# A change to a kernel

A Trainium2 kernel in raw Bass. Each change is traced through the code before it is run; then its result is given, and at the end why.

## The inputs

From the reference program:

~~~python
kernel_name = 'mk_seq_postln_d1_jaxref_r4_b56138'
_drawn_inputs = setup_inputs
def setup_inputs(seed: int=0):
    np.random.seed(seed)
    _w = jnp.asarray
    def _L0_attn_setup():
        import jax, jax.numpy as jnp
        import numpy as np
        import math
        D_MODEL = 512
        NUM_HEADS = 16
        HEAD_DIM = D_MODEL // NUM_HEADS
        key = jax.random.key(seed)
        k_x, k_wqkv, k_bqkv, k_wo, k_bo = jax.random.split(key, 5)
        B, S = (2, 512)
        scale = 1.0 / math.sqrt(D_MODEL)
        return {'x': jax.random.normal(k_x, (B, S, D_MODEL), dtype=jnp.float32), 'w_qkv': jax.random.normal(k_wqkv, (3 * D_MODEL, D_MODEL), dtype=jnp.float32) * scale, 'b_qkv': jax.random.normal(k_bqkv, (3 * D_MODEL,), dtype=jnp.float32) * 0.01, 'w_out': jax.random.normal(k_wo, (D_MODEL, D_MODEL), dtype=jnp.float32) * scale, 'b_out': jax.random.normal(k_bo, (D_MODEL,), dtype=jnp.float32) * 0.01}
    _L0_attn_in = _L0_attn_setup()
    def _L0_ffn_setup():
        import jax, jax.numpy as jnp
        import numpy as np
        ZERO_POINT = 128.0
        def _dequant(wq, scale):
            return (wq.astype(jnp.float32) - ZERO_POINT) * scale[:, None]
        key = jax.random.key(seed)
        ks = jax.random.split(key, 7)
        H, I = (512, 2048)
        B, S = (2, 512)
        hidden_state = jax.random.normal(ks[0], (B, S, H), dtype=jnp.float32)
        gate_w = jax.random.randint(ks[1], (I, H), 0, 64, dtype=jnp.int32)
        up_w = jax.random.randint(ks[2], (I, H), 0, 64, dtype=jnp.int32)
        down_w = jax.random.randint(ks[3], (H, I), 0, 64, dtype=jnp.int32)
        gate_scale = jax.random.uniform(ks[4], (I,), dtype=jnp.float32) * 0.02
        up_scale = jax.random.uniform(ks[5], (I,), dtype=jnp.float32) * 0.02
        down_scale = jax.random.uniform(ks[6], (H,), dtype=jnp.float32) * 0.02
        return {'hidden_state': hidden_state, 'gate_w': gate_w, 'gate_scale': gate_scale, 'up_w': up_w, 'up_scale': up_scale, 'down_w': down_w, 'down_scale': down_scale}
    _L0_ffn_in = _L0_ffn_setup()
    _d = {'L0_attn_x': _L0_attn_in['x'], 'L0_attn_w_qkv': _L0_attn_in['w_qkv'], 'L0_attn_b_qkv': _L0_attn_in['b_qkv'], 'L0_attn_w_out': _L0_attn_in['w_out'], 'L0_attn_b_out': _L0_attn_in['b_out'], 'L0_ffn_gate_w': _L0_ffn_in['gate_w'], 'L0_ffn_gate_scale': _L0_ffn_in['gate_scale'], 'L0_ffn_up_w': _L0_ffn_in['up_w'], 'L0_ffn_up_scale': _L0_ffn_in['up_scale'], 'L0_ffn_down_w': _L0_ffn_in['down_w'], 'L0_ffn_down_scale': _L0_ffn_in['down_scale']}
    _x0 = _d['L0_attn_x']
    _d['L0_attn_x'] = jax.random.normal(jax.random.fold_in(jax.random.key(seed), 1), (4, 512, 512), dtype=_x0.dtype)
    del _x0
    return _d
def setup_inputs(seed=0):
    import zlib
    import numpy as np
    out = dict(_drawn_inputs(seed))
    spreads = {}
    factors = {}
    for name, (base, spread) in spreads.items():
        noise = np.random.default_rng([zlib.crc32(name.encode()), seed]).standard_normal(out[name].shape)
        drawn = base * np.exp(spread * noise) if base else spread * noise
        out[name] = jnp.asarray(drawn.astype(out[name].dtype))
    for name, factor in factors.items():
        out[name] = (out[name] * factor).astype(out[name].dtype)
    return out
~~~

## The kernel

This version passes the check below. Parts that the changes do not touch are left out, as marked.

~~~python
import concourse.bass as bass
from concourse import mybir
from contextlib import ExitStack
from itertools import chain
def postln_block_kernel(nc: bass.Bass, x, w_qkv, b_qkv, w_out, b_out, gate_w, gate_scale, up_w, up_scale,
                        down_w, down_scale, out):
    F32, F32R, I32, U32 = mybir.dt.float32, mybir.dt.float32r, mybir.dt.int32, mybir.dt.uint32
    BF16 = mybir.dt.bfloat16
    ALU, ACT = mybir.AluOpType, mybir.ActivationFunctionType
    P = 128
    B, S, D = x.shape
    HD = 32
    H = D // HD
    I = gate_w.shape[0]
    ND = D // P
    NT = S // P
    NI = I // P
    HG = P // HD
    NG = H // HG
    NE = 3 * D
    QH = NT // 2
    GROUPS = B * NG
    SCALE = float(HD) ** -0.5
    EPS = 1e-5
    ZERO_POINT = 128.0
    EXACT = 257
    FLOOR = -3.0e38
    TPR = 4
    STEPS = 16
    SCORE_STEPS = {0: (0, (2,)), 3: (0, (3,)), 8: (1, (0, 1))}
    PER_GROUP = len(SCORE_STEPS)
    MAX_STEPS = {0: (0, 2, (0, 1, 2, 3)), 3: (0, 3, (0, 1)), 4: (0, 3, (2, 3)),
                 8: (1, 0, (0, 1, 2, 3)), 9: (1, 1, (0, 1)), 10: (1, 1, (2, 3))}
    EXP_STEPS = {1: (0, 2, (0, 1)), 2: (0, 2, (2, 3)), 4: (0, 3, (0, 1)), 5: (0, 3, (2, 3)),
                 9: (1, 0, (0, 1)), 10: (1, 0, (2, 3)), 11: (1, 1, (0, 1)), 13: (1, 1, (2, 3))}
    def tasks_of(hf):
        pairs = [(hf, kb, heads, (QH * hf, QH * hf + 1)) for kb in range(QH * hf + 1) for heads in ((0, 1), (2, 3))]
        return pairs + [(hf, QH * hf + 1, tuple(range(HG)), (QH * hf + 1,))]
    TASKS = tasks_of(0) + tasks_of(1)
    BLOCKS = len(TASKS)
    TASK_STEPS = [0, 0, 2, 8, 8, 10, 10, 12, 12, 15]
    PRODUCTS = [(0, 1), (2,), (3, 4), (5, 6), (7, 8), (9,)]
    PRODUCT_STEPS = [8, 8, 12, 12, STEPS, STEPS]
    INVERSE_STEP = 15
    SLOTS = 6
    X_STEPS = [4, 4, 6, 6]
    W_TILES = [(kind, n) for n in range(2) for kind in "qk"] + [("v", t) for t in range(NT)] + [
        (kind, n) for n in range(2, NG) for kind in "qk"] + [("o", n) for n in range(ND)]
    NW = len(W_TILES)
    W_STEPS = {(0, 4): 8, (0, 7): 9, (1, 2): 12, (1, 4): 10, (1, 7): 11, (1, 9): 13, (1, 13): 14, (2, 2): 15}
    W_ORDER = list(range(8)) + [W_STEPS[at] for at in sorted(W_STEPS)]
    def w_tile(kind, n):
        return W_TILES.index((kind, n))
    def w_row(i):
        kind, n = W_TILES[i]
        return "qkvo".index(kind) * D + n * P
    MM = 3 * ND
    LAST = B - 1
    EVEN = [8, 0, 0, 4, 0, 4, 8, 0, 6, 0, 6, 0, 6, 0, 0, 6]
# ... lines 60 to 72 left out
        before = [("o", b - 1, t) for t in range(QH, NT)] if b > 0 else []
# ... lines 74 to 80 left out
    def tasks_at(s):
        return [i for i in range(BLOCKS) if TASK_STEPS[i] == s]
    def products_at(s):
        return [m for m in range(len(PRODUCTS)) if PRODUCT_STEPS[m] == s]
    def x_at(G, s):
        return [t for t in range(NT) if X_STEPS[t] == s] if G % NG == 2 else []
    FILLING = [filling(G) for G in range(GROUPS)]
    ENDED = {}
# ... lines 89 to 92 left out
    WORK = 3
    PLACE = {}
    class Banks:
        def __init__(self):
            self.uses, self.ended, self.busy, self.now = [0] * WORK, list(range(-WORK, 0)), {}, 0
        def start(self, job):
            free = [i for i in range(WORK) if i not in self.busy.values()]
            i = min(free, key=lambda n: self.ended[n])
            PLACE[job] = (i, self.uses[i])
            self.uses[i] += 1
            self.busy[job] = i
        def end(self, job):
            self.now += 1
            self.ended[self.busy.pop(job)] = self.now
        def whole(self, *jobs):
            for job in jobs:
                self.start(job)
                self.end(job)
        def part(self, jobs, done, count):
            for n in range(done, done + count):
                if n % MM == 0:
                    self.start(jobs[n // MM])
                if n % MM == MM - 1:
                    self.end(jobs[n // MM])
# ... lines 117 to 135 left out
    y1_dram = nc.dram_tensor("y1_scratch", (B * S, D), F32, kind="Internal").ap()
    gate_short = nc.dram_tensor("gate_short", (I, D), BF16, kind="Internal").ap()
    up_short = nc.dram_tensor("up_short", (I, D), BF16, kind="Internal").ap()
    down_short = nc.dram_tensor("down_short", (D, I), BF16, kind="Internal").ap()
# ... lines 140 to 145 left out
    gate_v = gate_w.rearrange("(i p) d -> i p d", p=P)
    up_v = up_w.rearrange("(i p) d -> i p d", p=P)
    down_v = down_w.rearrange("(t p) (r c) -> r t p c", p=P, c=TPR * P)
    FIRST_PIECES = [("g", 0), ("u", 0), ("g", 1), ("u", 1)] + [("d", 0, t) for t in range(ND)]
    def pieces_at(i):
        r, t = i // TPR + 1, i % TPR
        return ([("g", i + 2), ("u", i + 2)] if i + 2 < NI else []) + [("d", r, t) if r < NI // TPR else ("y", t)]
    PIECES = FIRST_PIECES + [p for i in range(NI) for p in pieces_at(i)]
    WEIGHTS = [p for p in PIECES if p[0] != "y"]
    INTS = 2
    HIDS = NT
    SHIFTS = 2
    CHUNKS = NI // TPR
    TURNS = list(range(9)) + [("y", 0)] + list(range(9, 12)) + [("y", 2)] + list(range(12, NI))
    LOADS = len(scan_v) * B
    PER_SCAN = 2
    SCAN_FIRST = 2
    SCAN_AT = [(SCAN_FIRST, 10), (SCAN_FIRST, 14)] + [(SCAN_FIRST + n, s) for n in range(1, LOADS) for s in (6, 14)]
    def of_batch(view, b):
        return view[bass.ds(b, 1)].rearrange("o p t d -> (o p) t d")
    ctx = ExitStack()
    with ctx:
        def sb(name, shape, dt=F32, where=ctx):
            return where.enter_context(nc.sbuf_tensor(name, shape, dt))
        def sem(name):
            return ctx.enter_context(nc.semaphore(name))
# ... lines 172 to 184 left out
        minus_zero = sb("minus_zero", [P, 1])
# ... lines 186 to 212 left out
        P_WIDTH = [(qb + 1) * P for qb in range(NT)]
# ... lines 214 to 227 left out
        w_int = sb("w_int", [P, INTS, D], I32, ffn)
# ... lines 229 to 231 left out
        SPARE = D - 2 * NI
# ... lines 233 to 238 left out
        w_shift = sb("w_shift", [P, SHIFTS, D], F32, ffn)
# ... lines 240 to 246 left out
        exact_weights, wide_weights = (gateT, upT, downT), (gateT_wide, upT_wide, downT_wide)
        bank = [ctx.enter_context(nc.psum_tensor(f"bank{i}", [P, 512], F32)) for i in range(8)]
# ... lines 249 to 266 left out
        score_full = [sem(f"score_full{j}") for j in range(HG)]
# ... lines 268 to 287 left out
        fw_loaded = [sem(f"fw_loaded{i}") for i in range(INTS)]
        fw_shifted = sem("fw_shifted")
        short_ready = [sem(f"short_ready{r}") for r in range(CHUNKS)]
        staged = [[sem(f"staged_{kind}{r}") for r in range(CHUNKS)] for kind in "gud"]
        piece_full = sem("piece_full")
        fw_placed = sem("fw_placed")
# ... lines 294 to 314 left out
        def wait_alone(eng, sem, value):
            value = eng.to_reg(value) if not isinstance(value, int) else value
            eng.wait_ge(consts_ready, 1)
            eng.wait_ge(sem, value)
        def turns_of(ahead):
            return TURNS if ahead else list(range(NI))
        def piece_place(piece, weights):
            gateT, upT, downT = weights
            kind, n = piece[:2]
            if kind == "g":
                return gateT[:, :, n * P:(n + 1) * P]
            if kind == "u":
                return upT[:, :, n * P:(n + 1) * P]
            if kind == "d":
                return downT[:, TPR * n:TPR * (n + 1), piece[2] * P:(piece[2] + 1) * P]
            return yT_next[:, n, :].rearrange("p (t q) -> p t q", t=NT)
        def full_by(n, weights):
            return n + 1 if weights is wide_weights else sum(piece[0] == "y" for piece in PIECES[:n + 1])
        def piece_evicted(piece):
            if piece[0] == "y":
                return yT_kept, piece[1] + 1
            return fw_placed, WEIGHTS.index(piece) + 1
        def wait_full(eng, *job):
            i, n = PLACE[job]
            eng.wait_ge(work_full[i], n + 1)
        def wait_drained(eng, *job):
            i, n = PLACE[job]
            eng.wait_ge(work_drained[i], n + 1)
        def bank_of(*job):
            return work[PLACE[job][0]]
        def drained_of(*job):
            return work_drained[PLACE[job][0]]
        def evict_task(eng, G, i, copy):
            wait_full(eng, "t", G, i)
            copy(probsT[:, (G * BLOCKS + i) % SLOTS, :], bank_of("t", G, i)[:, :]).then_inc(drained_of("t", G, i), 1)
        def residual(b):
            return scan_buf if b == LAST else z_tok
        block = ctx.enter_context(nc.Block())
        @block.sync
        def _(sp):
            def load_w(i):
                kind, n = W_TILES[i]
                src = w_out[n * P:(n + 1) * P, :] if kind == "o" else w_qkv[w_row(i):w_row(i) + P, :]
                sp.dma_start(w_stage[:, i, :], src).then_inc(w_loaded[i], 16)
            def load_x(t):
                sp.dma_start(x_tok[:, t, :], x_v[0][:, t, :]).then_inc(x_first[t], 16)
# ... lines 361 to 375 left out
            def load_x_ahead(b):
                for t in range(NT):
                    wait_full(sp, "x", b - 1, t)
                if b < B:
                    sp.dma_start(x_tok[:, :, :], x_v[b]).then_inc(x_loaded, 16)
                else:
                    sp.wait_ge(y1_stored, 16 * NT)
                    sp.dma_start(x_tok[:, :, :], y1_v[0]).then_inc(x_loaded, 16)
            load_x_ahead(1)
            def store_y1(b):
                for t in range(NT):
                    sp.wait_ge(y1_done, b * NT + t + 1)
                    sp.dma_start(y1_v[b][:, t, :], z_tok[:, t, :]).then_inc(y1_stored, 16)
            def load_scan(n):
                if n == 0:
                    wait_full(sp, "w", NW - 1)
                else:
                    sp.wait_ge(scanned, n * PER_SCAN)
                sp.dma_start(scan_buf[:, :, :].bitcast(I32),
                             scan_v[n % len(scan_v)][n // len(scan_v)]).then_inc(scan_loaded, 16)
            def load_piece(m):
                kind, n = WEIGHTS[m][:2]
                if m >= INTS:
                    sp.wait_ge(fw_shifted, m - INTS + 1)
                src = gate_v[n] if kind == "g" else up_v[n] if kind == "u" else down_v[n, WEIGHTS[m][2]]
                sp.dma_start(w_int[:, m % INTS, :], src).then_inc(fw_loaded[m % INTS], 16)
            def load_short(r):
                sp.wait_ge(short_ready[r], 48)
                rows = slice(r * TPR * P, (r + 1) * TPR * P)
                for c in range(ND):
                    cols = slice(c * P, (c + 1) * P)
                    sp.dma_start(stage[r][:, 0, c, :], gate_short[rows, cols], transpose=True).then_inc(staged[0][r], 16)
                for c in range(ND):
                    cols = slice(c * P, (c + 1) * P)
                    sp.dma_start(stage[r][:, 1, c, :], up_short[rows, cols], transpose=True).then_inc(staged[1][r], 16)
                for t in range(TPR):
                    cols = slice((r * TPR + t) * P, (r * TPR + t + 1) * P)
                    sp.dma_start(stage[r][:, 2, t, :], down_short[:, cols], transpose=True).then_inc(staged[2][r], 16)
            for G in range(GROUPS):
                b, g = divmod(G, NG)
                if SCAN_FIRST <= G < SCAN_FIRST + LOADS:
                    load_scan(G - SCAN_FIRST)
                if g == 2 and b == LAST:
                    sp.wait_ge(scanned, LOADS * PER_SCAN)
                    sp.dma_start(scan_buf[:, :, :], x_v[b]).then_inc(z_loaded, 16)
                if g == 2 and b + 2 <= B:
                    load_x_ahead(b + 2)
                if g == 3 and b > 0:
                    store_y1(b - 1)
                    if b < LAST:
                        sp.wait_ge(y1_stored, b * (16 * NT))
                        sp.dma_start(z_tok[:, :, :], x_v[b]).then_inc(z_loaded, 16)
            wait_full(sp, "o", LAST - 1, NT - 1)
            load_short(0)
            load_short(1)
            for j in range(HG):
                sp.wait_ge(score_full[j], GROUPS * PER_GROUP)
            with nc.allow_non_contiguous_dma(reason="a scale per partition"):
                sp.dma_start(g_scale[:, :], gate_scale.rearrange("(c p) -> p c", p=P)).then_inc(scales_loaded, 16)
                sp.dma_start(u_scale[:, :], up_scale.rearrange("(c p) -> p c", p=P)).then_inc(scales_loaded, 16)
            sp.dma_start(d_scale[:, :], down_scale.partition_broadcast(P)).then_inc(scales_loaded, 16)
            for t in range(NT):
                wait_full(sp, "x", B, t)
            sp.dma_start(x_tok[:, :, :], y1_v[1]).then_inc(y_loaded, 16)
            for m in range(INTS):
                load_piece(m)
            for t in range(NT):
                wait_drained(sp, "o", B - 1, t)
            load_short(2)
            for m in range(INTS, len(WEIGHTS)):
                if m == INTS + len(FIRST_PIECES) + 6:
                    for t in range(TPR):
                        sp.wait_ge(*piece_evicted(("g", t)))
                        sp.wait_ge(*piece_evicted(("u", t)))
                        sp.wait_ge(*piece_evicted(("d", 0, t)))
                    load_short(3)
                load_piece(m)
            store_y1(B - 1)
            sp.wait_ge(y1_stored, 16 * B * NT)
            sp.dma_start(z_tok[:, :, :], y1_v[0]).then_inc(r_loaded, 16)
            def store_out(b):
                for t in range(NT):
                    wait_alone(sp, out_done, b * NT + t + 1)
                    sp.dma_start(of_batch(out_v, b)[:, t, :], z_tok[:, t, :]).then_inc(out_stored, 16)
            def ffn_batch(b, ahead):
                if ahead:
                    wait_alone(sp, yT_kept, b * ND)
                    sp.dma_start(x_tok[:, :, :], of_batch(y1_v, b + 1)).then_inc(y_loaded, 16)
                store_out(b - 1)
                wait_alone(sp, out_stored, b * (16 * NT))
                sp.dma_start(z_tok[:, :, :], of_batch(y1_v, b)).then_inc(r_loaded, 16)
# ... lines 467 to 472 left out
        def _(pool):
# ... lines 474 to 476 left out
            nc.gpsimd.memset(minus_zero[:, :], -ZERO_POINT)
            nc.gpsimd.memset(half_power[:, :], -0.5).then_inc(pool_step, 1)
            pool.wait_ge(pool_step, 1)
            nc.gpsimd.affine_select(out=ident[:, :], in_=ident[:, :], compare_op=ALU.not_equal, fill=1.0, base=0,
                                    pattern=[[-1, P]], channel_multiplier=1)
            nc.gpsimd.affine_select(out=causal[:, S - P:S], in_=causal[:, S - P:S], compare_op=ALU.is_ge, fill=FLOOR,
                                    base=0, pattern=[[-1, P]], channel_multiplier=1).then_inc(consts_ready, 1)
            def root(b, var, rstd):
                pool.wait_ge(var, b + 1)
                nc.gpsimd.tensor_tensor(ln_rstd[:, :], ln_var[:, :], half_power[:, :], ALU.pow).then_inc(rstd, 1)
            def apply_norm(b, t):
                if t == 0:
                    root(b, var_done, rstd_done)
                    wait_alone(pool, rstd_done, b + 1)
                nc.gpsimd.tensor_scalar(z_tok[:, t, :], z_tok[:, t, :], ln_mv[:, t, 0:1], ln_rstd[:, t:t + 1],
                                        ALU.subtract, ALU.mult).then_inc(y1_done, 1)
            def att_lo(G):
                b, g = divmod(G, NG)
                pool.wait_ge(att_hi_done, G + 1)
                nc.gpsimd.tensor_tensor(attT_lo[b % 2][:, g, :], attT[:, :], attT_hi[b % 2][:, g, :].bitcast(F32),
                                        ALU.subtract).then_inc(att_ready, 1)
            def widen_inverse(G):
                wait_alone(pool, inv_done, 2 * (G + 1))
                nc.gpsimd.tensor_copy(inv_wide[:, :, :, :], inv_sum[:, :, :].unsqueeze(3).broadcast_to(
                    (P, NT, HG, HD))).then_inc(inv_widened, 1)
            def add_bias(b):
                pool.wait_ge(bias_o_loaded, 16)
                pool.wait_ge(z_loaded, b * 16 + 16)
                for t in range(NT):
                    last = nc.gpsimd.tensor_tensor(residual(b)[:, t, :], residual(b)[:, t, :], bias_o[:, :], ALU.add)
                last.then_inc(res_ready, 1)
            def shorten(n):
                r, kind = divmod(n, 3)
                part = slice(r * TPR * P, (r + 1) * TPR * P)
                if kind == 0:
                    nc.gpsimd.dma_start(gate_short[part, :], gate_w[part, :]).then_inc(short_ready[r], 16)
                if kind == 1:
                    nc.gpsimd.dma_start(up_short[part, :], up_w[part, :]).then_inc(short_ready[r], 16)
                if kind == 2:
                    nc.gpsimd.dma_start(down_short[:, part], down_w[:, part]).then_inc(short_ready[r], 16)
            def choose_path():
                pool.wait_ge(scan_rows_done, 1)
                nc.gpsimd.tensor_reduce(scan_top[:, :], scan_rows[:, :], mybir.AxisListType.XYZWC, ALU.max).then_inc(scan_top_done, 1)
                pool.wait_ge(scan_top_done, 1)
                nc.gpsimd.tensor_scalar(wide_flag[:, :], scan_top[:, :], 0.0, None, ALU.is_gt).then_inc(scan_done, 1)
            for G in range(GROUPS):
                b, g = divmod(G, NG)
# ... lines 524 to 530 left out
                if g == 2 and b > 0:
                    for t in range(NT):
                        apply_norm(b - 1, t)
                if g == 0 and b > 0:
                    add_bias(b - 1)
            add_bias(LAST)
            att_lo(GROUPS - 1)
            for t in range(NT):
                apply_norm(B - 1, t)
            with pool.Fori(0, B - 1) as b:
                root(b, var2_done, rstd2_done)
            for t in range(NT):
                pool.wait_ge(var2_done, B + t)
                nc.gpsimd.tensor_tensor(ln_rstd[:, t:t + 1], ln_var[:, t:t + 1], half_power[:, t:t + 1],
                                        ALU.pow).then_inc(rstd2_done, 1)
        @block.scalar
        def _(act):
            act.wait_ge(consts_ready, 1)
            nc.scalar.activation(ln_rstd[:, :], half_power[:, :], ACT.Exp).then_inc(act_warm, 1)
            def w_hi(i):
                wait_full(act, "w", i)
                nc.scalar.activation(wT_hi[:, :, w_row(i):w_row(i) + P],
                                     bank_of("w", i)[:, :].rearrange("p (c e) -> p c e", c=ND),
                                     ACT.Copy).then_inc(w_hi_done, 1)
            def x_hi(b, t):
                wait_full(act, "x", b, t)
                nc.scalar.activation(xT_hi[:, :, t * P:(t + 1) * P],
                                     bank_of("x", b, t)[:, :].rearrange("p (c q) -> p c q", c=ND),
                                     ACT.Copy).then_inc(x_hi_done, 1)
            def exponential(G, qb, j):
                act.wait_ge(max_done, (G * NT + qb) * HG + j + 1)
                nc.scalar.activation(probs[qb][:, j, :], probs[qb][:, j, :], ACT.Exp, bias=neg_max[:, qb, j:j + 1],
                                     scale=-1.0, accum_out=row_sum[:, qb, j:j + 1]).then_inc(exp_done, 1)
            def keep_inverse(G):
                wait_full(act, "r", G)
                if G > 0:
                    act.wait_ge(att_ready, G)
                nc.scalar.activation(attT[:, :], bank_of("r", G)[:, :], ACT.Copy).then_inc(drained_of("r", G), 1)
            def att_hi(G):
                b, g = divmod(G, NG)
                act.wait_ge(normed, G + 1)
                nc.scalar.activation(attT_hi[b % 2][:, g, :], attT[:, :], ACT.Copy).then_inc(att_hi_done, 1)
            def scan(n):
                act.wait_ge(scan_loaded, (n // PER_SCAN + 1) * 16)
                w = NT // PER_SCAN
                t = n % PER_SCAN * w
                rows = scan_buf[:, t:t + w, :].rearrange("p t d -> p (t d)")
                nc.scalar.activation(rows, rows.bitcast(U32), ACT.Relu, bias=minus_exact[:, 0:1],
                                     accum_out=scan_sums[:, n:n + 1]).then_inc(scanned, 1)
# ... lines 580 to 614 left out
            att_hi(GROUPS - 1)
            def widen_piece(piece):
                kind = "gud".index(piece[0])
                if kind == 2:
                    r, t = piece[1:]
                    act.wait_ge(staged[kind][r], 16 * TPR)
                    nc.scalar.activation(downT[:, r * TPR + t, :], stage[r][:, kind, t, :], ACT.Identity,
                                         bias=minus_zero[:, 0:1]).then_inc(piece_evicted(piece)[0], 1)
                else:
                    r, t = divmod(piece[1], TPR)
                    act.wait_ge(staged[kind][r], 16 * ND)
                    nc.scalar.activation(piece_place(piece, exact_weights), stage[r][:, kind, :, t * P:(t + 1) * P],
                                         ACT.Identity, bias=minus_zero[:, 0:1]).then_inc(piece_evicted(piece)[0], 1)
            def evict_piece(n, weights):
                if weights is exact_weights and PIECES[n][0] != "y":
                    widen_piece(PIECES[n])
                    return
                act.wait_ge(piece_full, full_by(n, weights))
                nc.scalar.activation(piece_place(PIECES[n], weights),
                                     piece_bank[n % 2][:, :].rearrange("p (c e) -> p c e", c=TPR),
                                     ACT.Copy).then_inc(piece_evicted(PIECES[n])[0], 1)
            def gate_out(b, i, bank):
                act.wait_ge(gate_full, b * NI + i + 1)
                nc.scalar.activation(silu[:, i % 2, :], bank[:, :], ACT.Silu,
                                     scale=g_scale[:, i:i + 1]).then_inc(silu_done, 1)
            def hidden_hi(b, i):
                act.wait_ge(hid_done, b * NI + i + 1)
                nc.scalar.activation(hid_hi[:, i % HIDS, :], hid[:, i % 2, :], ACT.Copy).then_inc(hid_hi_done, 1)
            def y_hi(b):
                act.wait_ge(up_full, (b + 1) * NI)
                for c in range(ND):
                    act.wait_ge(yT_kept, b * ND + c + 1)
                    nc.scalar.activation(xT_hi[:, c, :], yT_next[:, c, :], ACT.Copy).then_inc(yT_hi_done, 1)
            def first_batch(weights):
                for n in range(len(FIRST_PIECES)):
                    if n == 0:
                        wait_full(act, "k", GROUPS - 1)
                    if FIRST_PIECES[n] == ("d", 0, 0):
                        wait_full(act, "o", B - 1, NT - 1)
                        act.wait_ge(res_ready, B)
                    evict_piece(n, weights)
                act.wait_ge(scales_loaded, 48)
                n = len(FIRST_PIECES)
                for i in range(NI):
                    gate_out(0, i, gate_acc[0])
                    hidden_hi(0, i)
                    for m in range(len(pieces_at(i))):
                        evict_piece(n + m, weights)
                    n += len(pieces_at(i))
            act.wait_ge(scan_done, 1)
            wide = act.value_load(wide_flag[0:1, 0:1], min_val=0, max_val=1)
            with act.If(wide < 1):
                first_batch(exact_weights)
            with act.If(wide > 0):
                first_batch(wide_weights)
            y_hi(0)
            def ffn_batch(b, ahead):
                turns = turns_of(ahead)
                for n, i in enumerate(turns):
                    if isinstance(i, tuple):
                        for c in (i[1], i[1] + 1):
                            act.wait_ge(yT_full, (b - 1) * ND + c + 1)
                            nc.scalar.activation(yT_next[:, c, :], (gate_acc, up_acc)[c % 2][n % 2][:, :],
                                                 ACT.Copy).then_inc(yT_kept, 1)
                    else:
                        gate_out(b, i, gate_acc[n % 2])
                        hidden_hi(b, i)
                if ahead:
                    y_hi(b)
# ... lines 684 to 687 left out
        def _(dve):
            nc.vector.memset(ln_stat[:, :, :], 0.0)
            nc.vector.memset(ln_mv[:, :, :], 0.0).then_inc(d_done, 1)
            dve.wait_ge(consts_ready, 1)
            def w_lo(i):
                dve.wait_ge(w_hi_done, W_ORDER.index(i) + 1)
                cols = slice(w_row(i), w_row(i) + P)
                nc.vector.tensor_tensor(wT_lo[:, :, cols], bank_of("w", i)[:, :].rearrange("p (c e) -> p c e", c=ND),
                                        wT_hi[:, :, cols].bitcast(F32), ALU.subtract).then_inc(drained_of("w", i), 1)
            def x_lo(b, t):
                dve.wait_ge(x_hi_done, b * NT + t + 1)
                tok = slice(t * P, (t + 1) * P)
                nc.vector.tensor_tensor(xT_lo[:, :, tok], bank_of("x", b, t)[:, :].rearrange("p (c q) -> p c q", c=ND),
                                        xT_hi[:, :, tok].bitcast(F32), ALU.subtract).then_inc(drained_of("x", b, t), 1)
            def queries_or_keys(kind, G):
                wait_full(dve, kind, G)
                chunk = "qk".index(kind) * NG + G % NG
                nc.vector.tensor_scalar((q_sb, k_sb)["qk".index(kind)][G % 2][:, :], bank_of(kind, G)[:, :],
                                        bias_qk[:, chunk:chunk + 1], None, ALU.add).then_inc(drained_of(kind, G), 1)
            def values(b, t):
                wait_full(dve, "v", b, t)
                nc.vector.tensor_tensor(v_tok[b % 2][:, t, :], bank_of("v", b, t)[:, :], bias_v[:, :],
                                        ALU.add).then_inc(drained_of("v", b, t), 1)
            def tile_max(G, qb, j):
                w = P_WIDTH[qb]
                first = P_WIDTH[0] if qb == 1 else 0
                dve.wait_ge(score_full[j], G * PER_GROUP + max(qb - 1, 0) + 1)
                nc.vector.tensor_tensor_reduce(
                    out=probs[qb][:, j, :], in0=score[j][:, first:first + w], in1=causal[:, S - w:S], scale=-SCALE, scalar=-FLOOR,
                    op0=ALU.add, op1=ALU.min, accum_out=neg_max[:, qb, j:j + 1]).then_inc(max_done, 1)
            def inverse_sum(G, hf):
                qbs = slice(QH * hf, QH * (hf + 1))
                dve.wait_ge(exp_done, (G * NT + QH * (hf + 1)) * HG)
                nc.vector.reciprocal(inv_sum[:, qbs, :], row_sum[:, qbs, :]).then_inc(inv_done, 1)
            def normalise(G):
                wait_drained(dve, "r", G)
                dve.wait_ge(pv_full, G + 1)
                nc.vector.tensor_tensor(attT[:, :], pv_acc[:, :], attT[:, :], ALU.mult).then_inc(normed, 1)
            def statistics(b, t, stat, mv):
                nc.vector.bn_stats(ln_stat[:, t, :], z_tok[:, t, :]).then_inc(stat, 1)
                wait_alone(dve, stat, b * NT + t + 1)
                nc.vector.bn_aggr(ln_mv[:, t, :], ln_stat[:, t, :]).then_inc(mv, 1)
            def variance(b, mv, var):
                dve.wait_ge(mv, (b + 1) * NT)
                nc.vector.tensor_scalar(ln_var[:, :], ln_mv[:, :, 1], EPS, None, ALU.add).then_inc(var, 1)
            def apply_norm(b, t, rstd, done):
                dve.wait_ge(rstd, b + 1)
                nc.vector.tensor_scalar(z_tok[:, t, :], z_tok[:, t, :], ln_mv[:, t, 0:1], ln_rstd[:, t:t + 1],
                                        ALU.subtract, ALU.mult).then_inc(done, 1)
            def outputs(b, t):
                wait_full(dve, "o", b, t)
                if t == 0:
                    dve.wait_ge(res_ready, b + 1)
                    if b == LAST:
                        dve.wait_ge(y1_stored, 16 * b * NT)
                nc.vector.tensor_tensor(z_tok[:, t, :], bank_of("o", b, t)[:, :], residual(b)[:, t, :],
                                        ALU.add).then_inc(drained_of("o", b, t), 1)
            def output_statistics(b, t):
                wait_drained(dve, "o", b, t)
                statistics(b, t, stat_done, mv_done)
            def take(job):
                if job[0] in "qk":
                    queries_or_keys(*job)
                if job[0] == "v":
                    values(*job[1:])
                if job[0] == "o":
                    outputs(*job[1:])
            def shift_piece(m):
                dve.wait_ge(fw_loaded[m % INTS], 16 * (m // INTS + 1))
                if m >= SHIFTS:
                    dve.wait_ge(*piece_evicted(WEIGHTS[m - SHIFTS]))
                nc.vector.tensor_scalar(w_shift[:, m % SHIFTS, :], w_int[:, m % INTS, :], -ZERO_POINT, None,
                                        ALU.add).then_inc(fw_shifted, 1)
            x_lo(0, 0)
            w_lo(0)
            x_lo(0, 1)
            x_lo(0, 2)
            x_lo(0, 3)
            w_lo(1)
            dve.wait_ge(bias_qk_loaded, 16)
            take(("q", 0))
            take(("k", 0))
# ... lines 770 to 781 left out
            for G in range(GROUPS):
                b, g = divmod(G, NG)
                if G == GROUPS - 1:
                    dve.wait_ge(scanned, LOADS * PER_SCAN)
                    nc.vector.tensor_reduce(scan_rows[:, :], scan_sums[:, :], mybir.AxisListType.X, ALU.max).then_inc(scan_rows_done, 1)
                for s in range(STEPS):
                    for job in ENDED.get(G * STEPS + s, []):
# ... lines 789 to 815 left out
            def hidden(b, i, bank):
                dve.wait_ge(up_full, b * NI + i + 1)
                dve.wait_ge(silu_done, b * NI + i + 1)
                nc.vector.scalar_tensor_tensor(out=hid[:, i % 2, :], in0=bank[:, :], scalar=u_scale[:, i:i + 1],
                                               in1=silu[:, i % 2, :], op0=ALU.mult, op1=ALU.mult).then_inc(hid_done, 1)
                dve.wait_ge(hid_hi_done, b * NI + i + 1)
                nc.vector.tensor_tensor(hid_lo[:, i % HIDS, :], hid[:, i % 2, :], hid_hi[:, i % HIDS, :].bitcast(F32),
                                        ALU.subtract).then_inc(hid_ready, 1)
            def y_lo(b):
                for c in range(ND):
                    dve.wait_ge(yT_hi_done, b * ND + c + 1)
                    nc.vector.tensor_tensor(xT_lo[:, c, :], yT_next[:, c, :], xT_hi[:, c, :].bitcast(F32),
                                            ALU.subtract).then_inc(yT_done, 1)
            def drain_down(b, t):
                dve.wait_ge(down_full, (b + 1) * NI - (NT - 1 - t if isinstance(b, int) and b == LAST else 0))
                nc.vector.tensor_tensor(d_scaled[:, t, :], down_acc[t][:, :], d_scale[:, :], ALU.mult).then_inc(d_done, 1)
            def add_residual(b, t):
                dve.wait_ge(d_done, b * NT + t + 2)
                nc.vector.tensor_tensor(z_tok[:, t, :], d_scaled[:, t, :], z_tok[:, t, :], ALU.add).then_inc(z2_done, 1)
                dve.wait_ge(z2_done, b * NT + t + 1)
                statistics(b, t, stat2_done, mv2_done)
            def finish(b):
                dve.wait_ge(r_loaded, b * 16 + 16)
                for t in range(NT):
                    add_residual(b, t)
                    yield
                variance(b, mv2_done, var2_done)
                yield
                for t in range(NT):
                    apply_norm(b, t, rstd2_done, out_done)
                    yield
            variance(B - 1, mv_done, var_done)
            for m in range(len(FIRST_PIECES)):
                shift_piece(m)
            m = len(FIRST_PIECES)
            dve.wait_ge(scales_loaded, 48)
            for i in range(NI):
                hidden(0, i, up_acc[0])
                for piece in pieces_at(i):
                    if piece in WEIGHTS:
                        shift_piece(m)
                        m += 1
            y_lo(0)
            for t in range(NT):
                drain_down(0, t)
            def ffn_batch(b, ahead):
                steps = finish(b - 1)
                for n, i in enumerate(turns_of(ahead)):
                    if not isinstance(i, tuple):
                        hidden(b, i, up_acc[n % 2])
                        next(steps, None)
                if ahead:
                    y_lo(b)
                    for t in range(NT):
                        drain_down(b, t)
            with dve.Fori(1, B - 1) as b:
                ffn_batch(b, True)
            ffn_batch(B - 1, False)
            dve.wait_ge(r_loaded, LAST * 16 + 16)
            for t in range(NT):
                drain_down(LAST, t)
                add_residual(LAST, t)
                dve.wait_ge(mv2_done, LAST * NT + t + 1)
                nc.vector.tensor_scalar(ln_var[:, t:t + 1], ln_mv[:, t, 1:2], EPS, None, ALU.add).then_inc(var2_done, 1)
                if t > 0:
                    apply_norm(LAST + t - 1, t - 1, rstd2_done, out_done)
# ... lines 882 to 885 left out
            def bank_for(*job):
                i, n = PLACE[job]
                if n > 0:
                    pe.wait_ge(work_drained[i], n)
                return work[i]
            def full_of(*job):
                return work_full[PLACE[job][0]]
            def transpose_weights(i):
                pe.wait_ge(w_loaded[i], 16)
                acc = bank_for("w", i)
                for c in range(ND):
                    last = nc.tensor.transpose(acc[:, c * P:(c + 1) * P], w_stage[:, i, c * P:(c + 1) * P], ident[:, :])
                last.then_inc(full_of("w", i), 1)
            def transpose_x(b, t):
                if b == 0:
                    pe.wait_ge(x_first[t], 16)
                elif t == 0:
                    pe.wait_ge(x_loaded, b * 16)
                acc = bank_for("x", b, t)
                for c in range(ND):
                    last = nc.tensor.transpose(acc[:, c * P:(c + 1) * P], x_tok[:, t, c * P:(c + 1) * P], ident[:, :])
                last.then_inc(full_of("x", b, t), 1)
# ... lines 908 to 964 left out
            def products(job):
                if job[0] in "qk":
                    return project(*job)
                return project_values(*job[1:]) if job[0] == "v" else project_out(*job[1:])
# ... lines 969 to 984 left out
            def transpose_task(G, i):
                hf, kb, heads, qbs = TASKS[i]
                if i == 0 or TASKS[i - 1][0] != hf:
                    pe.wait_ge(exp_done, (G * NT + QH * hf + 1) * HG + HG // 2)
                elif i == 1 or TASKS[i - 2][0] != hf:
                    pe.wait_ge(exp_done, (G * NT + QH * hf + 2) * HG)
                acc = bank_for("t", G, i)
                blocks = [(j, qb) for j in heads for qb in qbs]
                for m, (j, qb) in enumerate(blocks):
                    last = nc.tensor.transpose(acc[:, m * P:(m + 1) * P], probs[qb][:, j, kb * P:(kb + 1) * P],
                                               ident[:, :])
                last.then_inc(full_of("t", G, i), 1)
# ... lines 997 to 1016 left out
            def transpose_inverse(G):
                acc = bank_for("r", G)
                pe.wait_ge(inv_widened, G + 1)
                for qb in range(NT):
                    last = nc.tensor.transpose(acc[:, qb * P:(qb + 1) * P],
                                               inv_wide[:, qb, :, :].rearrange("p j d -> p (j d)"), ident[:, :])
                last.then_inc(full_of("r", G), 1)
# ... lines 1024 to 1077 left out
                def transpose_y(b, c, acc):
                    if c == 0:
                        pe.wait_ge(y_loaded, b * 16)
                    for t in range(NT):
                        last = nc.tensor.transpose(acc[:, t * P:(t + 1) * P], x_tok[:, t, c * P:(c + 1) * P], ident[:, :])
                    return last
# ... lines 1084 to 1099 left out
                def gate_up(b, i, n, arrived):
                    cols = slice(i * P, (i + 1) * P)
                    for kind, w, acc, full in (("g", w_gate, gate_acc, gate_full), ("u", w_up, up_acc, up_full)):
                        if isinstance(b, int) and b == 0:
                            pe.wait_ge(*piece_evicted((kind, i)))
                        for c in range(ND):
                            if i == 0 and kind == "g":
                                arrived(c)
                            nc.tensor.matmul(acc[n][:, :], w[:, c, cols], form(xT_hi[:, c, :]), start=c == 0, stop=False)
                            last = nc.tensor.matmul(acc[n][:, :], w[:, c, cols], form(xT_lo[:, c, :]), start=False, stop=c == ND - 1)
                        last.then_inc(full, 1)
                def down_block(b, i, t):
                    tok = slice(t * P, (t + 1) * P)
                    nc.tensor.matmul(down_acc[t][:, :], form(hid_hi[:, i % HIDS, tok]), w_down[:, i, :], start=i == 0, stop=False)
                    return nc.tensor.matmul(down_acc[t][:, :], form(hid_lo[:, i % HIDS, tok]), w_down[:, i, :], start=False,
                                            stop=i == NI - 1)
                def down(b, i):
                    pe.wait_ge(hid_ready, b * NI + i + 1)
                    if i == 0:
                        pe.wait_ge(d_done, b * NT + 1)
                        if isinstance(b, int) and b == 0:
                            for t in range(NT):
                                wait_drained(pe, "o", B - 1, t)
                            pe.wait_ge(normed, GROUPS)
                    for t in range(NT):
                        last = down_block(b, i, t)
                    last.then_inc(down_full, 1)
# ... lines 1127 to 1147 left out
                def ffn_batch(b, ahead):
                    turns = turns_of(ahead)
                    for n, i in enumerate(turns):
                        if n >= 2:
                            before = turns[n - 2]
                            if isinstance(before, tuple):
                                pe.wait_ge(yT_kept, b * ND + before[1] + 2)
                            else:
                                pe.wait_ge(hid_done, b * NI + before + 1)
                        if isinstance(i, tuple):
                            for c in (i[1], i[1] + 1):
                                transpose_y(b + 1, c, (gate_acc, up_acc)[c % 2][n % 2]).then_inc(yT_full, 1)
                            continue
                        gate_up(b, i, n % 2, lambda c: pe.wait_ge(yT_done, (b - 1) * ND + c + 1))
                        if i >= 1 and (ahead or i - 1 < NI - NT):
                            down(b, i - 1)
                    if ahead:
                        down(b, NI - 1)
# ... lines 1166 to 1183 left out
_INS = ['L0_attn_x', 'L0_attn_w_qkv', 'L0_attn_b_qkv', 'L0_attn_w_out', 'L0_attn_b_out', 'L0_ffn_gate_w',
        'L0_ffn_gate_scale', 'L0_ffn_up_w', 'L0_ffn_up_scale', 'L0_ffn_down_w', 'L0_ffn_down_scale']
def kernel(**inputs):
# ... lines 1187 to 1192 left out
    for name in _INS:
        a = _np.ascontiguousarray(inputs[name])
        arrays[f"in_{name}_dram"] = a
        args.append(nc.dram_tensor(f"in_{name}_dram", a.shape, _mybir.dt.from_np(a.dtype), kind="ExternalInput").ap())
    shape = inputs['L0_attn_x'].shape
    args.append(nc.dram_tensor("out_0_dram", shape, _mybir.dt.float32, kind="ExternalOutput").ap())
# ... lines 1199 to 1202 left out
~~~

## The check

Each version is built for the chip and then run in the instruction-level simulator with its race detector on. The run must end, and the outputs must be finite and agree with the reference within bounds. A version can fail by a data race, a semaphore race, a deadlock, NaN or inf, wrong values, a read of memory that it has not written, or a refusal by the build. The simulator fills memory that was never written with NaN and refuses most reads of bytes that still belong to an earlier tile.

## Change 1, to the kernel above

~~~diff
--- before.py
+++ after.py
@@ -393,12 +393,6 @@
                     sp.wait_ge(scanned, n * PER_SCAN)
                 sp.dma_start(scan_buf[:, :, :].bitcast(I32),
                              scan_v[n % len(scan_v)][n // len(scan_v)]).then_inc(scan_loaded, 16)
-            def load_piece(m):
-                kind, n = WEIGHTS[m][:2]
-                if m >= INTS:
-                    sp.wait_ge(fw_shifted, m - INTS + 1)
-                src = gate_v[n] if kind == "g" else up_v[n] if kind == "u" else down_v[n, WEIGHTS[m][2]]
-                sp.dma_start(w_int[:, m % INTS, :], src).then_inc(fw_loaded[m % INTS], 16)
             def load_short(r):
                 sp.wait_ge(short_ready[r], 48)
                 rows = slice(r * TPR * P, (r + 1) * TPR * P)
@@ -421,13 +415,13 @@
                 if g == 2 and b + 2 <= B:
                     load_x_ahead(b + 2)
                 if g == 3 and b > 0:
+                    if b == LAST:
+                        wait_full(sp, "o", LAST - 1, NT - 1)
+                        load_short(0)
                     store_y1(b - 1)
                     if b < LAST:
                         sp.wait_ge(y1_stored, b * (16 * NT))
                         sp.dma_start(z_tok[:, :, :], x_v[b]).then_inc(z_loaded, 16)
-            wait_full(sp, "o", LAST - 1, NT - 1)
-            load_short(0)
-            load_short(1)
             for j in range(HG):
                 sp.wait_ge(score_full[j], GROUPS * PER_GROUP)
             with nc.allow_non_contiguous_dma(reason="a scale per partition"):
@@ -437,19 +431,15 @@
             for t in range(NT):
                 wait_full(sp, "x", B, t)
             sp.dma_start(x_tok[:, :, :], y1_v[1]).then_inc(y_loaded, 16)
-            for m in range(INTS):
-                load_piece(m)
+            load_short(1)
             for t in range(NT):
                 wait_drained(sp, "o", B - 1, t)
             load_short(2)
-            for m in range(INTS, len(WEIGHTS)):
-                if m == INTS + len(FIRST_PIECES) + 6:
-                    for t in range(TPR):
-                        sp.wait_ge(*piece_evicted(("g", t)))
-                        sp.wait_ge(*piece_evicted(("u", t)))
-                        sp.wait_ge(*piece_evicted(("d", 0, t)))
-                    load_short(3)
-                load_piece(m)
+            for t in range(TPR):
+                sp.wait_ge(*piece_evicted(("g", t)))
+                sp.wait_ge(*piece_evicted(("u", t)))
+                sp.wait_ge(*piece_evicted(("d", 0, t)))
+            load_short(3)
             store_y1(B - 1)
             sp.wait_ge(y1_stored, 16 * B * NT)
             sp.dma_start(z_tok[:, :, :], y1_v[0]).then_inc(r_loaded, 16)
@@ -537,6 +527,14 @@
             att_lo(GROUPS - 1)
             for t in range(NT):
                 apply_norm(B - 1, t)
+            for j in range(HG):
+                pool.wait_ge(score_full[j], GROUPS * PER_GROUP)
+            for m in range(len(WEIGHTS)):
+                if m >= INTS:
+                    pool.wait_ge(*piece_evicted(WEIGHTS[m - INTS]))
+                kind, n = WEIGHTS[m][:2]
+                src = gate_v[n] if kind == "g" else up_v[n] if kind == "u" else down_v[n, WEIGHTS[m][2]]
+                nc.gpsimd.dma_start(w_int[:, m % INTS, :], src).then_inc(fw_loaded[m % INTS], 16)
             with pool.Fori(0, B - 1) as b:
                 root(b, var2_done, rstd2_done)
             for t in range(NT):
@@ -625,10 +623,20 @@
                     act.wait_ge(staged[kind][r], 16 * ND)
                     nc.scalar.activation(piece_place(piece, exact_weights), stage[r][:, kind, :, t * P:(t + 1) * P],
                                          ACT.Identity, bias=minus_zero[:, 0:1]).then_inc(piece_evicted(piece)[0], 1)
+            def shift_piece(m):
+                act.wait_ge(fw_loaded[m % INTS], 16 * (m // INTS + 1))
+                if m >= SHIFTS:
+                    act.wait_ge(piece_full, PIECES.index(WEIGHTS[m - SHIFTS]) + 1)
+                nc.scalar.activation(w_shift[:, m % SHIFTS, :], w_int[:, m % INTS, :], ACT.Identity,
+                                     bias=minus_zero[:, 0:1]).then_inc(fw_shifted, 1)
             def evict_piece(n, weights):
                 if weights is exact_weights and PIECES[n][0] != "y":
                     widen_piece(PIECES[n])
                     return
+                if weights is wide_weights and PIECES[n] in WEIGHTS:
+                    m = WEIGHTS.index(PIECES[n]) + 1
+                    if m < len(WEIGHTS):
+                        shift_piece(m)
                 act.wait_ge(piece_full, full_by(n, weights))
                 nc.scalar.activation(piece_place(PIECES[n], weights),
                                      piece_bank[n % 2][:, :].rearrange("p (c e) -> p c e", c=TPR),
@@ -666,6 +674,7 @@
             with act.If(wide < 1):
                 first_batch(exact_weights)
             with act.If(wide > 0):
+                shift_piece(0)
                 first_batch(wide_weights)
             y_hi(0)
             def ffn_batch(b, ahead):
@@ -752,12 +761,6 @@
                     values(*job[1:])
                 if job[0] == "o":
                     outputs(*job[1:])
-            def shift_piece(m):
-                dve.wait_ge(fw_loaded[m % INTS], 16 * (m // INTS + 1))
-                if m >= SHIFTS:
-                    dve.wait_ge(*piece_evicted(WEIGHTS[m - SHIFTS]))
-                nc.vector.tensor_scalar(w_shift[:, m % SHIFTS, :], w_int[:, m % INTS, :], -ZERO_POINT, None,
-                                        ALU.add).then_inc(fw_shifted, 1)
             x_lo(0, 0)
             w_lo(0)
             x_lo(0, 1)
@@ -845,16 +848,9 @@
                     apply_norm(b, t, rstd2_done, out_done)
                     yield
             variance(B - 1, mv_done, var_done)
-            for m in range(len(FIRST_PIECES)):
-                shift_piece(m)
-            m = len(FIRST_PIECES)
             dve.wait_ge(scales_loaded, 48)
             for i in range(NI):
                 hidden(0, i, up_acc[0])
-                for piece in pieces_at(i):
-                    if piece in WEIGHTS:
-                        shift_piece(m)
-                        m += 1
             y_lo(0)
             for t in range(NT):
                 drain_down(0, t)
~~~

### Trace

1. Hunks in order.
 - SP: `load_piece` is removed; it wrote `w_int`, waited `fw_shifted` and incremented `fw_loaded`.
 - SP loop: `load_short(0)` moves into G with g == 3, b == LAST, before `store_y1(LAST-1)`. It writes `stage[0]` and increments `staged[*][0]`.
 - SP tail: `load_short(1)` moves behind the `x_tok` load of `y1_v[1]`. The piece loops go, and `load_short(3)` keeps its twelve waits.
 - Pool: after the last `apply_norm`, waits on `score_full`, then 48 DMAs into `w_int[:, m % INTS, :]`, each for m >= 2 behind `piece_evicted(WEIGHTS[m - INTS])`.
 - ACT: new `shift_piece` (`w_int` to `w_shift`), called only from the wide path; `evict_piece` calls it one piece ahead; `shift_piece(0)` opens the wide branch.
 - DVE: `shift_piece` and all its calls are removed.

2. Which branch runs? The weights are `randint(..., 0, 64)`. The scan applies Relu to the uint32 value with `minus_exact` as bias; its name and `EXACT = 257` point to a subtraction of about that, though its memset is left out. Values up to 63 then sum to 0, so `is_gt` 0.0 gives `wide_flag` = 0. The branch `act.If(wide < 1)` runs `first_batch(exact_weights)`. The same branch is taken if every value is inside the exact limit, which is its purpose.

3. Piece counts. NI = 16, TPR = 4, ND = 4. `FIRST_PIECES` has 8 entries: g0, u0, g1, u1, d(0,0..3). `pieces_at(0)` gives g2, u2, d(1,0). `pieces_at(12)` gives g14, u14, y0. `WEIGHTS` has 16 + 16 + 16 = 48 entries, m = 0..47. `fw_placed` rises by one per weight piece, in order on ACT.

4. SP move of `load_short(0)`. Can it hang? It sits behind `wait_full(sp, "o", LAST - 1, NT - 1)`, the same wait as before. The outputs of batch LAST-1 must be full for the `y1_done` values that `store_y1(LAST - 1)` awaits next, so the wait adds no later event. `short_ready[0]` reaching 48 depends on `shorten` calls in the partly omitted Pool loop; those lines cannot be checked here. No cycle shows in the printed lines.

5. SP `load_short(1)`, `load_short(2)`, `load_short(3)`. ACT first needs `staged[0][1]` at g4, in `pieces_at(2)`. SP reaches `load_short(1)` after `wait_full(sp, "x", B, t)`, a wait the old order also had before the pieces. `load_short(3)` waits on g0..3, u0..3 and d(0,0..3). The latest of those is u3 in `pieces_at(1)`, whose sources are all in `staged[*][0]`. No member of `stage[3]` is needed there, so the tail moves on. All transposes stay on the SP stream; the Pool DMAs are plain int32 to int32 and add no second transposing stream.

6. Pool loads, progress. For m = 2 the wait is `fw_placed >= 1`; for m = 24, `fw_placed >= 23`; for m = 47, `fw_placed >= 46`. ACT in the exact branch reaches those through `widen_piece`, which waits only on `staged`. Its interleaved `gate_out` and `hidden_hi` need `gate_full`, `hid_done` and `scales_loaded`, none of which comes from Pool after this loop. Pool's `root(b, var2_done, ...)` follows the loop, and `var2_done` is needed only from batch 1 on. No deadlock.

7. Wide branch, briefly, though not run. ACT at piece m runs shift m+1, which needs load m+1; that load waits `fw_placed >= m`, pieces 0..m-1 evicted, which precedes it on ACT. The `w_shift` reuse is held by `piece_full` of piece m-1. There, ACT's wait on `fw_loaded` for load m-2 comes before eviction of m-2, so load m is ordered after load m-2 has landed and been read. The chain is complete there.

8. The same question in the exact branch: what orders load m after load m-2 in one slot? Both write `w_int[:, m % INTS, :]`: m = 0 and m = 2 write slot 0, m = 1 and m = 3 slot 1, m = 45 and m = 47 slot 1. The wait before load 2 is `fw_placed >= 1`. In this branch `evict_piece` takes `widen_piece(PIECES[n])` and returns:
 `act.wait_ge(staged[kind][r], 16 * ND)`, then an activation from `stage`, then the increment of `fw_placed`. It waits on no `fw_loaded` and reads no `w_int`.

9. Is `fw_loaded` awaited anywhere else on this path? The removed DVE `shift_piece` began with `dve.wait_ge(fw_loaded[m % INTS], ...)` and ran unconditionally, in both branches, and the removed SP wait `sp.wait_ge(fw_shifted, m - INTS + 1)` carried that back. The new waiter, ACT `shift_piece`, is reached only from `shift_piece(0)` under `wide > 0` or under `weights is wide_weights`. So with `wide` = 0 no engine waits on `fw_loaded`. The removal took this path's only wait on `fw_loaded` for these 48 DMAs.

10. Can the queue supply the order? Both are Pool DMAs. The Trainium skill's page on DMA bandwidth and descriptors states that descriptors start in order but a later one may complete while an earlier one has not finished writing, even on one engine's queue, and that only the full completion semaphore gives order. So the two writes of a slot are unordered.

11. Does timing keep them apart? Pool reaches load 0 after `apply_norm(B - 1, 3)`, whose statistics follow the last outputs. ACT may evict g0, u0, g1, u1 after `wait_full(act, "k", GROUPS - 1)`, before those outputs end. `fw_placed` may then already be 4 or more, so loads 0 to 5 can issue with no pause. Each moves 128 x 2048 bytes = 256 KiB, so loads 0 and 2 are likely in flight together. Even if separated in time, no semaphore edge connects them.

12. Consequence for values: no reader of `w_int` exists in the exact branch, so outputs are not altered by the overlap. The fault is an unordered write pair, reported by a detector rather than by the comparison. `fw_loaded` is not waited on there either, so no wait can be met by mixed increments.

13. Remaining places. The memory that `w_int` overlays is in left-out lines; the four `score_full` waits moved with it, but nothing more can be established. ACT Identity with an fp32 per-partition bias reads int32 from SBUF, on a path not executed. `minus_zero` is already written by Pool and read by the passing exact path. DVE's remaining waits (`scales_loaded`, `up_full`, `silu_done` among them) do not use `fw_loaded` or `fw_shifted`.

14. Weighing. Progress is intact and values should stay right. The certain finding is the write-after-write on `w_int` slots between Pool loads m-2 and m with the drawn weights, first at m = 2. The forecast is a data race; the main doubt is whether the detector treats DMAs on one Pool queue as ordered.

Verdict before the run: it fails with a data race (chance of passing: 14 in 100).

### Result

The version failed with a data race.

~~~text
RaceCondition: Single-core race (core 0)
WRITE(w_int) without proper synchronization with prior op WRITE(w_int) that updates fw_loaded0 to 16, but this WRITE only waited on fw_loaded0 >= 0. Both are SDMA packets (numbered per (queue, engine) ring, over the whole run, in the order their producers registered them): prior is packets on SWDGE queue 0 (qPoolDynamic) engines 0,1,2,3,4,5,6,7,8,9,10,11,12,13,14,15 (#12 on engine 0); current is packets on SWDGE queue 0 (qPoolDynamic) engines 0,1,2,3,4,5,6,7,8,9,10,11,12,13,14,15 (#14 on engine 0): same ring (engine 0), but no packet from #12 up to (not including) #14 carries DMB or WB, and a  [cut]
Prior Instruction I-507 :  PL DMACopy wait:S[score_full3]>=48 out=[dt.int32@w_int_set:[[1024, 128], [1, 512]]] in=[dt.int32@in_L0_ffn_gate_w_dram_set:[[512, 128], [1, 512]]] queue=qPoolDynamic mode=Copy oob_is_err=True cce_op=AluOpType.bypass single_packet=False ant_dge_precooked=False  update:S[fw_loaded0]+=16
Current Instruction I-510 :  PL DMACopy wait:S[fw_placed]>=1 out=[dt.int32@w_int_set:[[1024, 128], [1, 512]]] in=[dt.int32@in_L0_ffn_gate_w_dram_set+65536:[[512, 128], [1, 512]]] queue=qPoolDynamic mode=Copy oob_is_err=True cce_op=AluOpType.bypass single_packet=False ant_dge_precooked=False  update:S[fw_loaded0]+=16
~~~

## Trying a fix

Steps 8 to 10 found this fault: I-507 is Pool load 0 and I-510 load 2, both in slot 0, ordered only by `fw_placed` >= 1 while `fw_loaded0` >= 16 is never awaited. Pool must await each slot's landing, including the final two; the message is cut.

~~~diff
--- before.py
+++ after.py
@@ -533,7 +533,10 @@
                 if m >= INTS:
                     pool.wait_ge(*piece_evicted(WEIGHTS[m - INTS]))
+                    pool.wait_ge(fw_loaded[m % INTS], 16 * (m // INTS))
                 kind, n = WEIGHTS[m][:2]
                 src = gate_v[n] if kind == "g" else up_v[n] if kind == "u" else down_v[n, WEIGHTS[m][2]]
                 nc.gpsimd.dma_start(w_int[:, m % INTS, :], src).then_inc(fw_loaded[m % INTS], 16)
+            for i in range(INTS):
+                pool.wait_ge(fw_loaded[i], 16 * (len(WEIGHTS) // INTS))
             with pool.Fori(0, B - 1) as b:
                 root(b, var2_done, rstd2_done)
~~~

Load 2 now waits for 16, load 47 for 368, and the tail for 384 on each slot, exactly the increments of the earlier loads, so slot writes are serial in both branches. The waits depend only on DMAs already issued, so they add no cycle. The remaining risk is the earlier `load_short(0)`: the memory under `stage[0]` is in left-out lines and may still be in use. It is moderate, since its `wait_full` is kept. Chance of passing: 81 in 100.

The patched version passed the check.

The run confirms that waiting for each slot's last load cures the race; the patched version was not run on a chip. The overlap of two loads in one slot is given up. "never awaited" holds in the exact branch; in the wide one ACT awaits `fw_loaded`. The final two waits are not something Pool "must" have for the order of the slot writes: no write of `w_int` in Pool's loop follows. The `stage[0]` risk guessed at left-out lines.

## Why change 1 failed

The Trainium skill's page on DMA bandwidth and descriptors gives the rule: queue order starts descriptors, only the completion semaphore orders writes. Before the change DVE's unconditional landing wait, carried to SP by `fw_shifted`, protected each slot.

On a chip the two writes may overlap too, but nothing in the exact branch reads `w_int`, and in the wide branch ACT's wait orders them (not run). By the printed code this pair alters no output.

The trace in hindsight. The trace's forecast was right, by the real cause. Steps 8 and 9 decided it. The message settles the doubt of step 14: the checker does not take the order of one Pool queue as an order between two writes.

Step 13 is false in "the four `score_full` waits moved with it": SP keeps its own loop of waits, and Pool gains a second one; the message shows its last, `score_full3` at 48, which is 16 groups x 3.

Step 2's reading of `minus_exact`, step 4's `shorten` calls and step 13's memory of `w_int` rest on left-out lines. The patched version passed with `load_short(0)` in its new place. Step 7's wide branch stays not run.

To carry over. When loads into a rotating buffer move to another queue and their consumer moves into one branch, check for each branch that some executed wait on the load's own completion semaphore, by the engine that issues the next write of that slot or carried to it as `fw_shifted` did, precedes that write.
